# A change to a kernel

A Trainium2 kernel in raw Bass. Each change is traced through the code before it is run; then its result is given, and at the end why.

## The inputs

From the reference program:

~~~python
kernel_name = 'mk_macaron_d1_jaxref_r2_626f07'
~~~

The reference program's inputs, by name, type and shape:

~~~text
L0_attn_x: float32 [2, 2048, 1024]
L0_attn_w_attn: float32 [3072, 1024]
L0_attn_w_o: float32 [1024, 1024]
L0_ffn_in_gamma: float32 [1024]
L0_ffn_in_beta: float32 [1024]
L0_ffn_agg_w: float32 [1024, 1024]
L0_ffn_agg_b: float32 [1024]
L0_ffn_pn_gamma: float32 [1024]
L0_ffn_pn_beta: float32 [1024]
L0_ffn_d1_w: float32 [1024, 4096]
L0_ffn_d1_b: float32 [4096]
L0_ffn_d2_w: float32 [4096, 1024]
L0_ffn_d2_b: float32 [1024]
L0_ffn_bc_w: float32 [1024, 1024]
L0_ffn_bc_b: float32 [1024]
L0_ffn_gate_w: float32 [1024, 1024]
L0_ffn_gate_b: float32 [1024]
L0_ffn_out_gamma: float32 [1024]
L0_ffn_out_beta: float32 [1024]
~~~

## The kernel

This version passes the check below. Parts that the changes do not touch are left out, as marked.

~~~python
from dataclasses import dataclass
import concourse.bass as bass
from concourse import mybir
F32 = mybir.dt.float32
F16 = mybir.dt.float16
BF16 = mybir.dt.bfloat16
I32 = mybir.dt.int32
ALU = mybir.AluOpType
ACT = mybir.ActivationFunctionType
AX_X = mybir.AxisListType.X
P = 128
BANK = 512
B, T, D, H = 2, 2048, 1024, 4096
KD, KH = D // P, H // P
NT = T // P
TILES = B * NT
HALVES = D // BANK
GROUP = 2
GROUPS = TILES // GROUP
PER = BANK // P
PARTS = 3
PE_COLS = 32
K_STEPS = 4
EPS_OUTER = 1e-5
EPS_FFN = 1e-6
TOKEN_SCALE = 1024.0
QUERY_SCALE = 2.0 ** -20
VALUE_SCALE = 2.0 ** -19
EXPONENT_BITS = 0x7F800000
WEIGHT_TOP = 8192.0
TINY = 2.0 ** -100
NEVER = 3.0e38
GROUP_OF = [(b, g) for g in reversed(range(NT // GROUP)) for b in range(B)]
TILE_OF = [b * NT + g * GROUP + i for b, g in GROUP_OF for i in range(GROUP)]
ORDER_3 = sorted(range(TILES), key=lambda tile: TILE_OF.index(tile) + 5 * (tile % GROUP == 0))
X_RING, PAIR_RING, GATE_RING, FOLD_RING, ROW_RING = 3, 2, 2, 2, 3
PREP_RING, XS_RING, X3_RING, H3_RING, GATE3_RING, PAIR3_RING = 2, 3, 8, 5, 3, 3
PRODUCT_BANKS, TURN_BANKS = 4, 2
STAT_RING = 4
FOLD_SIZES = [2] + [1] * (KD - 2)
FOLD_FROM = [sum(FOLD_SIZES[:j]) for j in range(len(FOLD_SIZES))]
EARLY, LATE = 12, 3
SLACK = 2
LIGHT = {"t_" + kind: 1.2 for kind in (
    "vectors", "rows", "rows_turn", "slack", "mean", "var", "scales", "sums", "sums_turn", "gelu", "parts", "out")}
LIGHT.update(t_high=0.7, t_low=0.7)
SHARE = {"t_unit": 2.0}
ROWS_REST = 6
VECTOR_ROWS, BIAS_ROWS, THOUGHT_ROWS = range(3)
V_IN_G, V_IN_B, V_AGG_B, V_PN_G, V_PN_B, V_D2_B, V_BC_B = range(7)
@dataclass
class Think:
    kind: str
    info: tuple
    fetch: list
    pe: int = 0
    dve: int = 0
    act: int = 0
    pool: int = 0
    whole: int = 0
    tops: int = 0
    unit: int = 0
RAISES = {
    "rows": (0, 0, 0, 0, 0, 0, 0), "slack": (0, 0, 0, 0, 0, 0, 0), "vectors": (2, 2, 0, 0, 0, 0, 0),
    "rows_turn": (1, 1, 0, 0, 0, 0, 0), "mean": (1, 1, 0, 0, 0, 0, 0), "var": (1, 2, 0, 1, 0, 0, 0),
    "whole": (0, 0, 0, 0, 1, 0, 0), "whole_top": (0, 0, 0, 0, 1, 1, 0), "scales": (0, 1, 0, 0, 0, 0, 0),
# ... lines 67 to 72 left out
SCALED = KD * COLS_1 + KH
# ... lines 74 to 91 left out
FOR_LOADS, FOR_SPLITS, FOR_FIRST = [0, 1, 2, 3], [4, 5, 6, 7], [8, 9]
UNIT_SLOTS = 10
LOW3_AT, PAIR3_AT, SQUARES3_AT = (6, 4, 0), (7, 5, 1), 2
class Thoughts:
    def __init__(self):
# ... lines 97 to 104 left out
        self.think(1)
        self.at_start = []
        for n, load in enumerate(self.loads):
            if load.before is None:
                self.at_start.append(n)
            else:
                self.by_use[self.use_of(load.before)].fetch.append(n)
    def use_of(self, owner):
        kind, n = owner
        if kind == "split":
            return ("unit", self.splits[n].unit)
        load = self.loads[n]
        return ({"whole": "whole", "top": "whole", "keep": "low", "pair": "unit"}[load.how], load.used)
    def take(self, slot, owner):
        before, self.taken[slot] = self.taken.get(slot), owner
        return before
# ... lines 121 to 137 left out
    def how(tau, step, matrix, pair):
        if matrix in ("agg", "bc"):
            return "whole"
        if tau == 0:
            return ("top", "whole" if pair % 2 else "keep", "whole" if pair % 2 else "pair")[min(step, 2)]
        return "keep" if step == 0 and pair % 2 else "pair"
# ... lines 144 to 146 left out
        def rest(times=SLACK):
            raw.extend([("slack",)] * times)
        def norm(source, dest, eps, gamma, beta):
            raw.append(("mean", source))
            rest()
            raw.append(("var", source, dest, eps, gamma, beta))
            rest()
# ... lines 154 to 180 left out
        def finished(turn):
            rest(SLACK + tau)
            raw.append(turn)
            rest()
# ... lines 185 to 213 left out
        first = next(i for i, s in enumerate(raw) if s[0] == "unit" or tau and s[0] == "pair")
# ... lines 215 to 230 left out
    def put_splits(self, tau, pair):
        for kind in ("high", "low"):
            for n in pair:
                self.put(tau, [(kind, n)])
# ... lines 235 to 249 left out
THOUGHTS = Thoughts()
LOADS, SPLITS = THOUGHTS.loads, THOUGHTS.splits
SCALED_BY = THOUGHTS.by_use["scales"].dve + 1
STORE_2 = len(SPLITS) // 2
STORE_OF = {(LOADS[s.load].matrix, LOADS[s.load].k, LOADS[s.load].c): n for n, s in enumerate(SPLITS)}
def paced(main, other, pace, counted=None):
    other, made, due = list(other), [], 0.0
    for piece in main:
        made.append(piece)
        if counted is None or piece[0] in counted:
            due += pace
            while due >= 1.0:
                due -= 1.0
                if other:
                    made.append(other.pop(0))
    return made + other
FIRST_PASS = [0.0, 2.4, 1.2] + [3.6] * (KD - 3)
def time_of(piece):
    if piece[:3] == ("fold", "qk", 0):
        return FIRST_PASS[piece[3]]
    if piece[0] == "fold":
        return (1.83 if piece[1] == "qk" else 1.28) * FOLD_SIZES[piece[2]]
    return {"turn": 0.55, "wo_turn": 0.55, "gate": 1.71, "q": 2.67, "v": 1.71, "score": 1.75, "collect": 1.3}[piece[0]]
# ... lines 273 to 289 left out
def plan_fold(m):
    out = []
    for j, size in enumerate(FOLD_SIZES):
        for e in range(KD):
            out.append(("fold", m, j, e))
            if e == 4 and j:
                out.extend(("fold_store", m, FOLD_FROM[j - 1] + i) for i in range(FOLD_SIZES[j - 1]))
    return out
# ... lines 298 to 317 left out
def plan_prep(n):
    out = []
    for i in range(GROUP):
        u = n * GROUP + i
        out += [("prep_norm", u), ("prep_h", u), ("rest",), ("prep_beta", u), ("prep_y", u), ("rest",), ("prep_x1", u),
                ("prep_stats", u), ("rest",), ("x1_store", u), ("prep_h1", u), ("rest",), ("prep_low", u),
                ("group_turn", u)]
    return out
def plan_value(n, i, h):
    return [("v", n, i, h, third) for third in range(3)] + [("v_low", n, i, h)]
# ... lines 328 to 336 left out
    def values(*order):
        made = []
        for i, h in order:
            more = plan_value(n, i, h)
            made = made[:-1] + more[:2] + [made[-1]] + more[2:] if made else more
        return made
# ... lines 343 to 347 left out
def collects_of(n):
    b, g = GROUP_OF[n]
    t0, t1 = n * GROUP, n * GROUP + 1
    out = []
    if n >= B:
        after = (n - B) * GROUP
        out.append((after, after, t1))
    out.append((t1, t1, t0))
    if g == 0:
        out.append((t0, t0, None))
    return out
COLLECTS = [(n, *c) for n in range(GROUPS) for c in collects_of(n)]
COLLECT_OF = {u: c for c, (_, u, _, _) in enumerate(COLLECTS)}
LAST_TOKENS = [COLLECT_OF[TILE_OF.index(b * NT + NT - 1)] for b in range(B)]
def plan_attention(n, values):
    out = [("x1_fetch", c) for c, (at, *_) in enumerate(COLLECTS) if at == n]
    out += [("score", n, 1, third) for third in range(3)] + [("score_high", n, 1), ("score", n, 0, 0), ("score_low", n, 1)]
    out += [("score", n, 0, third) for third in (1, 2)] + [("score_high", n, 0), values[0], ("score_low", n, 0)] + values[1:]
    for c, (at, *_) in enumerate(COLLECTS):
        if at == n:
            out += [("collect", c, 0), ("collect", c, 1), ("x2_stats", c)]
    return out
def plan_prepare_3():
    out = [("x3", 0), ("x3", 1), ("load_3",)]
    for n in range(2):
        out += [("h3", n), ("rest",), ("low_3", n), ("turn_3", n)]
        if n == 0:
            out.append(("publish", 1))
    return out + [("x3", 2), ("x3", 3)]
def plan_stage_2(first, last):
    out = []
    for n in range(first, last):
        out += [("prep_fetch", n + 1)]
        products, values = plan_products(n)
        out += paced(products + plan_attention(n, values), plan_prep(n + 1), 1.3, PE_PIECES)
    return out
def plan_last_group():
    n = GROUPS - 1
    products, values = plan_products(n)
    attention = plan_attention(n, values)
    fetches = [piece for piece in attention if piece[0] == "x1_fetch"]
    at = products.index(("q", n, KD - 1)) + 1
    rest = products[at:] + [piece for piece in attention if piece not in fetches]
    return products[:at] + fetches, paced(rest, plan_prepare_3(), 0.8, PE_PIECES)
# ... lines 392 to 417 left out
PE_PIECES = {"fold", "turn", "gate", "wo_turn", "q", "v", "score", "collect"}
def rounded_ahead(m, fetches):
    out = [("round", m, 0)]
    for k in range(KD):
        out += ([("round", m, k + 1)] if k + 1 < KD else []) + [("split", m, k)] + fetches[k:k + 1]
    return out
def split_side(m):
    out = [("side_high", m, 0)]
    for e in range(KD):
        out += ([("side_high", m, e + 1)] if e + 1 < KD else []) + [("side_low", m, e)]
    return out
# ... lines 429 to 465 left out
    before = [(kind, u) for kind in ("prep_norm", "prep_beta") for u in range(GROUP)]
# ... lines 467 to 479 left out
PLAN = whole_plan()
# ... lines 481 to 496 left out
BANK_AT = {key: n for n, key in enumerate(k for piece in PLAN for k in opened_banks(piece))}
TURN_AT = {piece: n for n, piece in enumerate(
    p for p in PLAN if p[0] in ("turn", "wo_turn", "scale_a"))}
SPLIT_TURN_AT = {piece: n for n, piece in enumerate(
    p for p in PLAN if p[0] == "turn")}
MOMENT_AT = {piece: n for n, piece in enumerate(
    p for p in PLAN if p[0] in ("norm", "prep_y", "prep_stats", "x2_stats", "sum_3"))}
SPLIT_AT = {piece: n for n, piece in enumerate(p for p in PLAN if p[0] == "split")}
SCALE_AT = {piece[1]: n for n, piece in enumerate(p for p in PLAN if p[0] == "scale_b")}
class Tally:
    def __init__(self, sem):
        self.sem, self.n = sem, 0
    def up(self):
        self.n += 1
        return self.sem
def macaron_kernel(nc, x, w_attn, w_o, in_gamma, in_beta, agg_w, agg_b, pn_gamma, pn_beta,
# ... lines 513 to 516 left out
    def dram(name, shape):
        return nc.dram_tensor(name, shape, F32, kind="Internal").ap()
# ... lines 519 to 522 left out
    row_dram = dram("row_scratch", [B * KD, P])
    wq, wk, wv = (w_attn[i * D:(i + 1) * D, :] for i in range(3))
    def sbuf(name, shape, dtype=F32):
        return nc.alloc_sbuf_tensor(name, shape, dtype)
    product_banks = nc.alloc_psum_tensor("product_banks", [P, PRODUCT_BANKS, BANK], F32)
    turn_banks = nc.alloc_psum_tensor("turn_banks", [P, TURN_BANKS, BANK], F32)
    thought_acc = nc.alloc_psum_tensor("thought_acc", [P, BANK], F32)
    thought_turn = nc.alloc_psum_tensor("thought_turn", [P, BANK], F32)
# ... lines 531 to 538 left out
    thought_units = sbuf("thought_units", [P, len(FOR_LOADS + FOR_SPLITS), D])
    wide_a, wide_b = sbuf("wide_a", [P, KD, D]), sbuf("wide_b", [P, KD, D])
    thought, centred, squares = (sbuf(n, [P, B, KD]) for n in ("thought", "centred", "squares"))
    t_small = sbuf("t_small", [P, 3, B])
# ... lines 543 to 547 left out
    narrow_in, narrow_hidden = sbuf("narrow_in", [P, KD, PARTS * B]), sbuf("narrow_hidden", [P, KH, PARTS * B])
    t_wide = sbuf("t_wide", [P, BANK])
    vectors = sbuf("vectors", [P, P])
    d1_bias = sbuf("d1_bias", [P, KH])
    scale_stat = {m: sbuf(f"scale_stat_{m}", [P, KD + 3]) for m in SCALE_AT}
# ... lines 553 to 571 left out
    bias_3 = gate_arena[:, 0, :]
    x3_slots = pg_slots + [wide_b[:, i, :] for i in range(X3_RING - PREP_RING)]
    h3_slots = [tile_at(i) for i in (12, 3, 8, 9, 4)]
    low3_slots, pair3_slots = ([thought_units[:, i, :] for i in places] for places in (LOW3_AT, PAIR3_AT))
# ... lines 576 to 581 left out
    def as_pair(ap):
        return ap.bitcast(F16).rearrange("p (h k t) -> p h k t", h=2, k=KD)
    def as_group(ap):
        return ap.rearrange("p a d -> p (a d)").bitcast(F16).rearrange("p (h k t) -> p h k t", h=2, k=KD)
    def halves_of(wide):
        v = wide[:, :, :].rearrange("p k d -> p (k d)").bitcast(F16).rearrange("p (h k d) -> p h k d", h=2, k=KD)
        return v[:, 0], v[:, 1]
    group_of = lambda n: as_group(first_groups[n] if n < 2 else group_slots[n % 2])
    gate_high, gate_low = halves_of(gate_arena)
    qk_high, qk_low = halves_of(wide_a)
    vo_high, vo_low = halves_of(wide_b)
    fold_side = {"wv": wide_b, "wo": wide_a}
    spare = {"wv": [key_weights[:, :, :, :].rearrange("p i s t -> p (i s t)"), row_slots[0]], "wo": row_slots[1:]}
    fold_parts = lambda m, e: in_parts(fold_side[m][:, e - 2, :] if e >= 2 else spare[m][e])
    split_into = {"gate": (gate_high, gate_low), "qk": (qk_high, qk_low), "vo": (vo_high, vo_low)}
    rows_of = lambda m, k: gate_row_slots[k] if m == "gate" else row_slots[
        (KD + (0 if m == "qk" else KD) + k) % ROW_RING]
    queries = gate_arena[:, 4:8, :].rearrange("p i d -> p (i d)").bitcast(F16).rearrange(
        "p (i h k t) -> p i h k t", h=2, k=KD, t=P)
    query_place = lambda u: 0 if u % GROUP else 1 + (u // GROUP) % 3
    value_parts = lambda u: in_parts(v1_slot if u % GROUP else v0_slots[(u // GROUP) % 3])
    weights_place = lambda u: 0 if u % GROUP else 1 + (u // GROUP) % 3
    weights_of = lambda u, side: in_parts(key_weights[:, weights_place(u), side, :])
    def scores_of(n, i):
        t0, t1 = n * GROUP, n * GROUP + 1
        if i == 0:
            found = [(t0, 0, keep_own), (t1, 1, keep_prev)]
        else:
            found = [(t1, 0, keep_own)]
            if n >= B:
                found.append(((n - B) * GROUP, 1, keep_prev))
        return sorted(found, key=lambda f: query_place(f[0]))
    sem = nc.alloc_semaphore
    ring = lambda name, n: [sem(f"{name}{i}") for i in range(n)]
    constants, zeroed = sem("constants"), sem("zeroed")
    q_piece, k_piece = ring("dma_q_piece", KD), ring("dma_k_piece", KD)
    unit_in, parts_out = ring("dma_unit", UNIT_SLOTS), ring("dma_parts_out", len(FOR_SPLITS))
    vectors_in, d1_bias_in, rows_in = sem("dma_vectors"), sem("dma_d1_bias"), sem("dma_thought_in")
    row_out, thought_row_in = sem("dma_row_out"), sem("dma_thought_row")
    gate_row_in, row_in = ring("dma_gate_row", KD), ring("dma_row", ROW_RING)
    bias_in, params_in = sem("dma_bias"), sem("dma_params")
    gate_saved, gate_loaded = sem("dma_gate_saved"), sem("dma_gate_loaded")
    x_in, gate_out = ring("dma_x", X_RING), ring("dma_gate_out", GATE_RING)
    fold_out = ring("dma_fold_out", FOLD_RING)
    px_in, pg_in, x1_out = (ring(n, PREP_RING) for n in ("dma_px", "dma_pg", "dma_x1_out"))
    xs_in, x2_out = ring("dma_xs", XS_RING), ring("dma_x2_out", XS_RING)
    group_in, pair3_in = ring("dma_group", GROUP), ring("dma_pair3", PAIR3_RING)
    x3_in, out_out = ring("dma_x3", X3_RING), ring("dma_out", X3_RING)
    product_full, product_out = sem("product_full"), ring("product_out", PRODUCT_BANKS)
    turn_full, turn_out = sem("turn_full"), ring("turn_out", TURN_BANKS)
    rounded = sem("rounded")
    largest = {m: sem(f"largest_{m}") for m in SCALE_AT}
    side_high, side_split = ({m: sem(f"{name}_{m}") for m in ("wv", "wo")} for name in ("side_high", "side_split"))
    top_found = sem("top_found")
    high_made, split_done = sem("high_made"), sem("split_done")
    scale_made = sem("scale_made")
    moments_made, rstd_made = sem("moments_made"), sem("rstd_made")
# ... lines 639 to 646 left out
    mean3_made, squared_3 = sem("mean3_made"), sem("squared_3")
    t_pe, t_dve, t_act, t_pool = (sem(f"thought_{n}") for n in ("pe", "dve", "act", "pool"))
    whole_used, unit_used = sem("whole_used"), sem("unit_used")
    tops_found = [sem("tops_found_act"), sem("tops_found_dve")]
    unit_high, unit_low = sem("unit_high"), sem("unit_low")
    act_own_sem, dve_own_sem, pool_own_sem = sem("act_own"), sem("dve_own"), sem("pool_own")
    VALUE_AT = {piece[1:]: n for n, piece in enumerate(p for p in PLAN if p[0] == "v_low")}
    SCORE_AT = {piece[1:]: n for n, piece in enumerate(p for p in PLAN if p[0] == "score_low")}
# ... lines 655 to 658 left out
    def await_turned(eng, key):
        at = TURN_AT[key]
        eng.wait_ge(turn_out[at % TURN_BANKS], at // TURN_BANKS + 1)
    def await_free(eng, key):
        at = BANK_AT[key]
        if at >= PRODUCT_BANKS:
            eng.wait_ge(product_out[at % PRODUCT_BANKS], at // PRODUCT_BANKS)
    def await_out(eng, key):
        at = BANK_AT[key]
        eng.wait_ge(product_out[at % PRODUCT_BANKS], at // PRODUCT_BANKS + 1)
    def out_of(key):
        return product_out[BANK_AT[key] % PRODUCT_BANKS]
    vector_of = lambda v, b: vectors[:, (v * B + b) * KD:(v * B + b + 1) * KD]
    def await_unit(eng, n):
        eng.wait_ge(unit_in[LOADS[n].slot], 16 * LOADS[n].turn)
    def await_stored(eng, n):
        eng.wait_ge(parts_out[n % len(FOR_SPLITS)], 16 * (n // len(FOR_SPLITS) + 1))
# ... lines 676 to 685 left out
            eng.wait_ge(unit_used, LOADS[n].used + 1)
        else:
            eng.wait_ge(unit_low, LOADS[n].used + 1)
    def await_thoughts(eng, slot):
        await_left(eng, THOUGHTS.taken[slot])
    def sync_program():
        sp = nc.sync
        def fetch_unit(n):
            load = LOADS[n]
            if load.before is not None:
                await_left(sp, load.before)
            if load.how == "pair":
                stored = STORE_OF[load.matrix, load.k, load.c]
                await_stored(sp, stored)
                source = parts_dram[stored * P:(stored + 1) * P, :]
            else:
                w = {"agg": agg_w, "d1": d1_w, "d2": d2_w, "bc": bc_w}[load.matrix]
                source = w[load.k * P:(load.k + 1) * P, load.c * D:(load.c + 1) * D]
            sp.dma_start(unit_at(load.slot), source).then_inc(unit_in[load.slot], 16)
        for kind, *a in PLAN:
            if kind == "start":
                for e in range(2):
                    sp.dma_start(wide_b[:, e, :], wq[e * P:(e + 1) * P, :]).then_inc(q_piece[e], 16)
                    sp.dma_start(wide_a[:, e, :], wk[e * P:(e + 1) * P, :]).then_inc(k_piece[e], 16)
                sp.wait_ge(zeroed, 1)
                names = (in_gamma, in_beta, agg_b, pn_gamma, pn_beta, d2_b, bc_b)
                for v, vec in enumerate(names):
                    for b in range(B):
                        at = (v * B + b) * KD
                        sp.dma_start(t_wide[at:at + KD, 0:P], vec.rearrange("(k p) -> k p", p=P)).then_inc(
                            vectors_in, 16)
                sp.dma_start(t_wide[0:KH, BIAS_ROWS * P:(BIAS_ROWS + 1) * P],
                             d1_b.rearrange("(k p) -> k p", p=P)).then_inc(d1_bias_in, 16)
                for b in range(B):
                    sp.dma_start(t_wide[b * KD:(b + 1) * KD, THOUGHT_ROWS * P:(THOUGHT_ROWS + 1) * P],
                                 x[b, T - 1, :].rearrange("(k p) -> k p", p=P)).then_inc(rows_in, 16)
                for e in range(2, KD):
                    sp.dma_start(wide_b[:, e, :], wq[e * P:(e + 1) * P, :]).then_inc(q_piece[e], 16)
                    sp.dma_start(wide_a[:, e, :], wk[e * P:(e + 1) * P, :]).then_inc(k_piece[e], 16)
                    fetch_unit(THOUGHTS.at_start[e - 2])
                for n in THOUGHTS.at_start[KD - 2:]:
                    fetch_unit(n)
                sp.dma_start(bias_1, gate_b.partition_broadcast(P)).then_inc(bias_in, 16)
            elif kind == "gate_rows":
                for k in range(KD):
                    sp.dma_start(gate_row_slots[k], gate_w[k * P:(k + 1) * P, :]).then_inc(gate_row_in[k], 16)
            elif kind == "wo_rows":
                n, = a
                if n < ROW_RING:
                    sp.wait_ge(split_done, SPLIT_AT[("split", "gate", X_RING - 1 + n)] + 1)
                else:
                    sp.wait_ge(turn_full, TURN_AT[("wo_turn", n - ROW_RING, 1)] + 1)
                sp.dma_start(row_slots[n % ROW_RING], w_o[n * P:(n + 1) * P, :]).then_inc(row_in[n % ROW_RING], 16)
            elif kind == "wv_piece":
                n, = a
                sp.wait_ge(product_full, BANK_AT[("fold", "qk", KD - 1, 1)] + 1)
                sp.dma_start(wide_b[:, n, :], wv[n * P:(n + 1) * P, :]).then_inc(q_piece[n], 16)
            elif kind == "fold_store":
                m, d = a
                for h in range(HALVES):
                    await_out(sp, ("fold", m, d, h))
                sp.dma_start(fold_dram[m][d * P:(d + 1) * P, :], fold_slots[d % FOLD_RING]).then_inc(
                    fold_out[d % FOLD_RING], 16)
            elif kind == "fold_rows":
                m, k = a
                at = KD + (0 if m == "qk" else KD) + k
                before = at - ROW_RING
                if k < ROW_RING and m == "qk":
                    sp.wait_ge(product_full, BANK_AT[("fold", "vo", KD - 1, 1)] + 1)
                if before < KD:
                    sp.wait_ge(turn_full, TURN_AT[("wo_turn", before, 1)] + 1)
                else:
                    was = ("qk", before - KD) if before < 2 * KD else ("vo", before - 2 * KD)
                    sp.wait_ge(split_done, SPLIT_AT[("split", *was)] + 1)
                stored = KD // FOLD_RING * (0 if m == "qk" else 1) + k // FOLD_RING + 1
                sp.wait_ge(fold_out[k % FOLD_RING], 16 * stored)
                sp.dma_start(row_slots[at % ROW_RING], fold_dram[m][k * P:(k + 1) * P, :]).then_inc(
# ... lines 763 to 782 left out
            elif kind == "t_rows" and a[0].info[0] == 1:
                sp.wait_ge(t_dve, a[0].dve)
                sp.wait_ge(row_out, 16)
                for b in range(B):
                    c = LAST_TOKENS[b]
                    await_out(sp, ("collect", c, 0))
                    await_out(sp, ("collect", c, 1))
                    sp.dma_start(t_wide[b * KD:(b + 1) * KD, THOUGHT_ROWS * P:(THOUGHT_ROWS + 1) * P],
                                 xs_slots[c % XS_RING][P - 1:P, :].rearrange("o (k p) -> o k p", p=P)).then_inc(
                        rows_in, 16)
# ... lines 793 to 797 left out
            elif kind == "t_out":
                t, = a
                sp.wait_ge(t_dve, t.dve + 1)
                sp.dma_start(row_dram, t_wide[0:B * KD, 0:P]).then_inc(row_out, 16)
            elif kind == "publish":
                tau, = a
# ... lines 804 to 806 left out
                else:
                    for slot in FOR_FIRST:
                        await_left(sp, THOUGHTS.taken[slot])
                sp.dma_start(thought_row[:, :, :].rearrange("p b d -> p (b d)"),
                             row_dram.rearrange("k p -> (k p)").partition_broadcast(P)).then_inc(thought_row_in, 16)
# ... lines 812 to 827 left out
            elif kind == "group_turn":
# ... lines 829 to 836 left out
                else:
                    for slot in FOR_SPLITS:
                        await_left(sp, THOUGHTS.first_left[slot])
                sp.dma_start_transpose(
                    group_of(n).rearrange("p h k t -> p (h k) t")[:, :, i * P:(i + 1) * P],
# ... lines 842 to 869 left out
            elif kind == "load_3":
                sp.wait_ge(product_full, BANK_AT[("q", GROUPS - 1, KD - 2)] + 1)
                sp.wait_ge(gate_saved, 16 * KD)
                sp.dma_start(wide_a[:, :, :].rearrange("p k d -> p (k d)"), gate_pair_dram).then_inc(gate_loaded, 16)
                sp.wait_ge(product_full, tokens_read(GROUPS - 2))
                sp.dma_start(bias_3, gate_b.partition_broadcast(P)).then_inc(bias_in, 16)
# ... lines 876 to 901 left out
            if kind[:2] == "t_":
                for n in a[0].fetch:
                    fetch_unit(n)
        for s in range(X3_RING):
            sp.wait_ge(out_out[s], 16 * (TILES // X3_RING))
    def tensor_program():
        pe = nc.tensor
        def third_of_product(bank, third, left, right):
            for n in range(third * KD, (third + 1) * KD):
                k, (i, j) = n // 3, ((0, 0), (0, 1), (1, 0))[n % 3]
                mm = pe.matmul(bank, left(i, k), right(j, k), start=(n == 0), stop=(n == 3 * KD - 1))
            return mm
        def turn_half(source, key):
            at = TURN_AT[key]
            if at >= TURN_BANKS:
                pe.wait_ge(turn_out[at % TURN_BANKS], at // TURN_BANKS)
            for s in range(PER):
                k = key[-1] * PER + s
                mm = pe.transpose(turn_ap(key)[:, s * P:(s + 1) * P], source[:, k * P:(k + 1) * P], identity[:, :])
            mm.then_inc(turn_full, 1)
        for kind, *a in PLAN:
            if kind == "start":
                pe.wait_ge(constants, 1)
                pe.wait_ge(zeroed, 1)
            elif kind == "fold":
                m, j, e = a
                keys = [("fold", m, FOLD_FROM[j] + i, h) for i in range(FOLD_SIZES[j]) for h in range(HALVES)]
                if j == 0:
                    if m == "qk":
                        pe.wait_ge(q_piece[e], 16)
                        pe.wait_ge(k_piece[e], 16)
                    else:
                        pe.wait_ge(side_split["wv"], e + 1)
                        pe.wait_ge(side_split["wo"], e + 1)
                for key in keys:
                    d, h = key[2:]
                    if e == 0:
                        await_free(pe, key)
                    if m == "qk":
                        mm = pe.matmul(bank_ap(key), wide_b[:, e, d * P:(d + 1) * P],
                                       wide_a[:, e, h * BANK:(h + 1) * BANK], start=(e == 0), stop=(e == KD - 1))
                    else:
                        for n, (i, j) in enumerate(((0, 0), (0, 1), (1, 0))):
                            mm = pe.matmul(bank_ap(key), fold_parts("wv", e)[:, i, d * P:(d + 1) * P],
                                           fold_parts("wo", e)[:, j, h * BANK:(h + 1) * BANK], start=(e == n == 0),
                                           stop=(e == KD - 1 and n == PARTS - 1))
                    if e == KD - 1:
                        mm.then_inc(product_full, 1)
            elif kind == "scale_a":
                m, = a
                at = TURN_AT[(kind, m)]
                if at >= TURN_BANKS:
                    pe.wait_ge(turn_out[at % TURN_BANKS], at // TURN_BANKS)
                pe.wait_ge(top_found, SCALE_AT[m] + 1)
                pe.matmul(turn_ap((kind, m))[:, 0:1], mean_maker[:, :], scale_stat[m][:, KD:KD + 1], start=True,
                          stop=True).then_inc(turn_full, 1)
# ... lines 958 to 1040 left out
                for side, other in enumerate(values):
                    for n, (i, j) in enumerate(((0, 0), (0, 1), (1, 0))):
                        mm = pe.matmul(bank_ap(key), weights_of(u, side)[:, i],
                                       value_parts(other)[:, j, h * BANK:(h + 1) * BANK], start=(side == n == 0),
                                       stop=(side == len(values) - 1 and n == PARTS - 1))
                mm.then_inc(product_full, 1)
            elif kind == "gate_3":
                n, h, third = a
                key = ("gate_3", n, h)
                if third == 0:
                    await_free(pe, key)
                    if h == 0:
                        pe.wait_ge(pair3_in[n % PAIR3_RING], 16 * (n // PAIR3_RING + 1))
                        if n == 0:
                            pe.wait_ge(gate_loaded, 16)
                pair, cols = as_pair(pair3_slots[n % PAIR3_RING]), slice(h * BANK, (h + 1) * BANK)
                mm = third_of_product(bank_ap(key), third, lambda i, k: pair[:, i, k, :],
                                      lambda j, k: (qk_high, qk_low)[j][:, k, cols])
                if third == 2:
                    mm.then_inc(product_full, 1)
            elif kind == "t_vectors":
                for block, ready, value in ((VECTOR_ROWS, vectors_in, 16 * 7 * B), (BIAS_ROWS, d1_bias_in, 16)):
                    pe.wait_ge(ready, value)
                    if block:
                        pe.wait_ge(t_dve, 1)
                    pe.transpose(thought_turn[:, 0:P], t_wide[:, block * P:(block + 1) * P],
                                 identity[:, :]).then_inc(t_pe, 1)
            elif kind == "t_rows_turn":
                t, = a
                pe.wait_ge(rows_in, 16 * B * (t.info[0] + 1))
                pe.wait_ge(t_dve, t.dve)
                pe.transpose(thought_turn[:, 0:P], t_wide[:, THOUGHT_ROWS * P:(THOUGHT_ROWS + 1) * P],
                             identity[:, :]).then_inc(t_pe, 1)
            elif kind in ("t_mean", "t_var"):
                t, = a
                source = thought if kind == "t_mean" else squares
                pe.wait_ge(t_dve, t.dve)
                pe.matmul(thought_turn[:, 0:B * KD], mean_maker[:, :],
                          source[:, :, :].rearrange("p b k -> p (b k)"), start=True, stop=True).then_inc(t_pe, 1)
            elif kind in ("t_whole", "t_whole_top", "t_unit", "t_pair"):
                t, = a
                _, both, matrix, pair, first, last = t.info
                if first:
                    pe.wait_ge(t_dve, t.dve)
                    if matrix == "d2":
                        pe.wait_ge(t_act, t.act)
# ... lines 1087 to 1091 left out
                if kind in ("t_whole", "t_whole_top"):
                    values = narrow_hidden if matrix == "d2" else narrow_in
                    for i in range(2):
                        unit = unit_at(LOADS[both[i]].slot)
                        for h in range(HALVES):
                            at = PE_COLS * (2 * i + h)
                            mm = pe.matmul(thought_acc[at:at + PARTS * B, :], values[:, pair[i][0], :],
                                           unit[:, h * BANK:(h + 1) * BANK], start=first, stop=last)
                    mm.then_inc(whole_used, 1)
                else:
                    for part in range(2):
                        for i in range(2):
                            unit = parts_at((SPLITS if kind == "t_unit" else LOADS)[both[i]].slot)
                            value = thought_parts[:, scaled_at(matrix, *pair[i]) % KH, :]
                            for h in range(HALVES):
                                at = PE_COLS * (2 * i + h)
                                mm = pe.matmul(thought_acc[at:at + PARTS * B, :], value,
                                               unit[:, part, h * BANK:(h + 1) * BANK], start=first and part == 0,
                                               stop=last and part == 1)
                    mm.then_inc(unit_used, 1)
            elif kind == "t_sums_turn":
                t, = a
                pe.wait_ge(t_dve, t.dve)
                for s in range(PER):
                    mm = pe.transpose(thought_turn[:, s * P:(s + 1) * P], t_wide[:, s * P:(s + 1) * P],
                                      identity[:, :])
                mm.then_inc(t_pe, 1)
            elif kind == "t_out":
                t, = a
                pe.wait_ge(t_dve, t.dve)
                pe.matmul(thought_turn[0:B * KD, 0:P], spread[:, :, :].rearrange("p b k -> p (b k)"),
                          identity[:, :], start=True, stop=True).then_inc(t_pe, 1)
    def scalar_program():
        act = nc.scalar
        own = Tally(act_own_sem)
        def round_half(key, high):
            act.wait_ge(turn_full, TURN_AT[key] + 1)
            tiles = slice(key[-1] * PER, (key[-1] + 1) * PER)
            act.activation(high[:, tiles], turn_ap(key).rearrange("p (k t) -> p k t", t=P), ACT.Copy,
                           scale=TOKEN_SCALE).then_inc(rounded, 1)
        for kind, *a in PLAN:
            if kind == "fold" and a[2] == KD - 1:
                m, j, _ = a
                for i in range(FOLD_SIZES[j]):
                    d = FOLD_FROM[j] + i
                    at = (0 if m == "qk" else KD) + d
                    if at >= FOLD_RING:
                        act.wait_ge(fold_out[d % FOLD_RING], 16 * (at // FOLD_RING))
                        was = ("qk", at - FOLD_RING) if at - FOLD_RING < KD else ("vo", at - FOLD_RING - KD)
                        act.wait_ge(largest[was[0]], was[1] + 1)
                    for h in range(HALVES):
                        key = ("fold", m, d, h)
                        act.wait_ge(product_full, BANK_AT[key] + 1)
                        act.activation(fold_slots[d % FOLD_RING][:, h * BANK:(h + 1) * BANK], bank_ap(key), ACT.Copy,
                                       scale=1.0 if m == "qk" else inverse["wo"][:, :]).then_inc(out_of(key), 1)
                    if m == "qk":
                        for h in range(HALVES):
                            await_out(act, ("fold", m, d, h))
# ... lines 1150 to 1152 left out
            elif kind == "round":
# ... lines 1154 to 1156 left out
                else:
                    at = KD + (0 if m == "qk" else KD) + k
                    act.wait_ge(row_in[at % ROW_RING], 16 * (at // ROW_RING + 1))
                if k == 0:
# ... lines 1161 to 1165 left out
            elif kind == "wo_turn":
                n, h = a
                if n == 0 and h == 0:
                    act.wait_ge(product_full, BANK_AT[("fold", "qk", KD - 1, 1)] + 1)
                at = TURN_AT[(kind, n, h)]
                act.wait_ge(turn_full, at + 1)
# ... lines 1172 to 1293 left out
            elif kind == "t_high":
# ... lines 1295 to 1297 left out
                at = scaled_at(load.matrix, load.k, load.c)
                act.wait_ge(t_dve, SCALED_BY)
                await_unit(act, split.load)
                if split.before is not None:
# ... lines 1302 to 1306 left out
            elif kind == "t_gelu":
                t, = a
                act.wait_ge(t_dve, t.dve)
                act.activation(narrow_hidden[:, :, 0], hidden[:, 0, :], ACT.Gelu).then_inc(own.up(), 1)
                act.wait_ge(own.sem, own.n)
                act.activation(narrow_hidden[:, :, 1], hidden[:, 1, :], ACT.Gelu).then_inc(t_act, 1)
    def vector_program():
# ... lines 1314 to 1333 left out
        def split_half(key, high, low):
            dve.wait_ge(rounded, SPLIT_TURN_AT[key] + 1)
            tiles = slice(key[-1] * PER, (key[-1] + 1) * PER)
            dve.scalar_tensor_tensor(out=low[:, tiles], in0=turn_ap(key).rearrange("p (k t) -> p k t", t=P),
                                     scalar=TOKEN_SCALE, in1=high[:, tiles], op0=ALU.mult,
                                     op1=ALU.subtract).then_inc(turn_out[TURN_AT[key] % TURN_BANKS], 1)
        def scaled_gate(key, res, bias):
            dve.wait_ge(product_full, BANK_AT[key] + 1)
            cols = slice(key[2] * BANK, (key[2] + 1) * BANK)
            dve.scalar_tensor_tensor(out=res[:, cols], in0=bank_ap(key), scalar=inverse["gate"][:, :],
                                     in1=bias[:, cols], op0=ALU.mult, op1=ALU.add).then_inc(out_of(key), 1)
        for kind, *a in PLAN:
            if kind == "start":
                dve.memset(mean_maker[:, :], 1.0 / D).then_inc(own.up(), 1)
                dve.memset(minus_half[:, :], -0.5).then_inc(own.up(), 1)
                dve.memset(narrow_in[:, :, :], 0.0).then_inc(own.up(), 1)
                dve.memset(narrow_hidden[:, :, :], 0.0).then_inc(own.up(), 1)
                dve.memset(thought_acc[:, :], 0.0).then_inc(own.up(), 1)
                dve.wait_ge(own.sem, own.n)
                dve.memset(t_wide[:, :], 0.0).then_inc(zeroed, 1)
            elif kind == "gate_max":
                k, = a
                dve.wait_ge(gate_row_in[k], 16)
                dve.tensor_reduce(scale_stat["gate"][:, k:k + 1], gate_row_slots[k], AX_X, ALU.max,
                                  apply_absolute_value=True).then_inc(largest["gate"], 1)
            elif kind == "top":
                m, k = a
                if m == "wv":
                    dve.wait_ge(q_piece[k], 32)
                elif k == 0:
                    await_turned(dve, ("wo_turn", KD - 1, 0))
                    await_turned(dve, ("wo_turn", KD - 1, 1))
                dve.tensor_reduce(scale_stat[m][:, k:k + 1], fold_side[m][:, k, :], AX_X, ALU.max,
                                  apply_absolute_value=True).then_inc(largest[m], 1)
            elif kind == "side_low":
                m, e = a
                dve.wait_ge(side_high[m], e + 1)
                if e >= 2:
                    dve.wait_ge(side_split[m], e - 1)
                dve.scalar_tensor_tensor(out=fold_parts(m, e)[:, 1], in0=fold_side[m][:, e, :],
                                         scalar=scale_stat[m][:, KD + 2:KD + 3], in1=fold_parts(m, e)[:, 0],
                                         op0=ALU.mult, op1=ALU.subtract).then_inc(side_split[m], 1)
            elif kind == "fold" and a[2] == KD - 1:
                m, j, _ = a
                for d in range(FOLD_FROM[j], FOLD_FROM[j] + FOLD_SIZES[j]):
                    for h in range(HALVES):
                        await_out(dve, ("fold", m, d, h))
                    dve.tensor_reduce(scale_stat[m][:, d:d + 1], fold_slots[d % FOLD_RING], AX_X, ALU.max,
                                      apply_absolute_value=True).then_inc(largest[m], 1)
            elif kind == "scale_a":
# ... lines 1384 to 1431 left out
            elif kind == "score_scale":
                dve.wait_ge(scale_made, len(SCALE_AT))
                dve.scalar_tensor_tensor(out=score_scale[:, :], in0=inverse["qk"][:, :],
                                         scalar=1.0 / (QUERY_SCALE * TOKEN_SCALE * P),
                                         in1=scale_stat["norm"][:, KD + 2:KD + 3], op0=ALU.mult,
# ... lines 1437 to 1600 left out
                dve.tensor_scalar(st[:, 2:3], st[:, 1:2], 1.0 / D, EPS_FFN, ALU.mult, ALU.add).then_inc(moments_made, 1)
            elif kind == "beta_3":
                n, = a
                xb = x3_slots[n % X3_RING]
                dve.wait_ge(h3_made, n + 1)
                dve.tensor_tensor(xb, xb, half_beta[:, :], ALU.add).then_inc(beta_added, 1)
            elif kind == "end_3":
                n, = a
                hb, xb = h3_slots[n % H3_RING], x3_slots[n % X3_RING]
                at = MOMENT_AT[("sum_3", n)]
                st = stats[at % STAT_RING]
                dve.wait_ge(squared_3, n + 1)
                dve.scalar_tensor_tensor(out=hb, in0=hb, scalar=st[:, 3:4], in1=half_gamma[:, :],
                                         op0=ALU.add, op1=ALU.mult).then_inc(own.up(), 1)
                dve.wait_ge(own.sem, own.n)
                dve.wait_ge(rstd_made, at + 1)
                dve.wait_ge(beta_added, TILES + n + 1)
                dve.scalar_tensor_tensor(out=xb, in0=hb, scalar=st[:, 4:5], in1=xb, op0=ALU.mult,
                                         op1=ALU.add).then_inc(ended_3, 1)
            elif kind == "t_vectors":
                dve.wait_ge(t_pe, 1)
                dve.tensor_copy(vectors[:, 0:7 * B * KD], thought_turn[:, 0:7 * B * KD]).then_inc(t_dve, 1)
                dve.wait_ge(t_pe, 2)
                dve.tensor_copy(d1_bias[:, :], thought_turn[:, 0:KH]).then_inc(t_dve, 1)
            elif kind == "t_rows_turn":
                t, = a
                dve.wait_ge(t_pe, t.pe + 1)
                dve.tensor_copy(thought[:, :, :].rearrange("p b k -> p (b k)"), thought_turn[:, 0:B * KD]).then_inc(
                    t_dve, 1)
            elif kind == "t_mean":
                t, = a
                sums = thought_turn[:, 0:B * KD].rearrange("p (b k) -> p b k", b=B)
                dve.wait_ge(t_pe, t.pe + 1)
                dve.tensor_reduce(t_small[:, 0, :], sums, AX_X, ALU.add).then_inc(own.up(), 1)
                dve.wait_ge(own.sem, own.n)
                for b in range(B):
                    dve.tensor_scalar(centred[:, b, :], thought[:, b, :], t_small[:, 0, b:b + 1], None,
                                      ALU.subtract).then_inc(own.up(), 1)
                dve.wait_ge(own.sem, own.n)
                dve.tensor_tensor(squares[:, :, :], centred[:, :, :], centred[:, :, :], ALU.mult).then_inc(t_dve, 1)
            elif kind == "t_var":
                t, = a
                _, _, dest, eps, gamma, beta = t.info
                sums = thought_turn[:, 0:B * KD].rearrange("p (b k) -> p b k", b=B)
                dve.wait_ge(t_pe, t.pe + 1)
                dve.tensor_reduce(t_small[:, 1, :], sums, AX_X, ALU.add).then_inc(own.up(), 1)
                dve.wait_ge(own.sem, own.n)
                dve.tensor_scalar(t_small[:, 1, :], t_small[:, 1, :], eps, None, ALU.add).then_inc(t_dve, 1)
                dve.wait_ge(t_pool, t.pool + 1)
                for b in range(B):
# ... lines 1651 to 1662 left out
                    else:
                        made.then_inc(t_dve, 1)
            elif kind == "t_whole_top":
                _, both, matrix, pair, *_ = a[0].info
# ... lines 1667 to 1670 left out
            elif kind == "t_scales":
# ... lines 1672 to 1684 left out
                dve.wait_ge(own.sem, own.n)
                dve.tensor_scalar(exponent, exponent, 1.0 / (2.0 * WEIGHT_TOP), None, ALU.mult).then_inc(t_dve, 1)
            elif kind == "t_parts":
                t, = a
                _, matrix = t.info
                dve.wait_ge(t_dve, t.dve)
                if matrix == "d2":
                    dve.wait_ge(t_act, t.act)
                for b in range(B):
                    if matrix == "d1":
                        value = narrow_in[:, :, b].unsqueeze(1).to_broadcast([P, COLS_1, KD])
                        scaled, inv = (v.rearrange("p (c k) -> p c k", c=COLS_1) for v in (
                            hidden[:, b, :], unit_inverse[:, 0:KH]))
                    else:
                        value, scaled, inv = narrow_hidden[:, :, b], hidden[:, b, :], unit_inverse[:, KH:2 * KH]
                    dve.tensor_tensor(scaled, value, inv, ALU.mult).then_inc(own.up(), 1)
                left = hidden[:, :, :].rearrange("p b k -> p k b")
                parts = thought_parts[:, :, :].rearrange("p k (i b) -> p i k b", b=B)
                for i in range(PARTS - 1):
# ... lines 1704 to 1708 left out
                    else:
                        dve.tensor_tensor(parts[:, i + 1], left, parts[:, i], ALU.subtract).then_inc(t_dve, 1)
            elif kind == "t_low":
                _, n = a[0].info
# ... lines 1713 to 1719 left out
            elif kind == "t_sums":
                t, = a
                dve.wait_ge(whole_used, t.whole)
                dve.wait_ge(unit_used, t.unit)
                dve.tensor_copy(t_wide[:, :], thought_acc[:, :]).then_inc(t_dve, 1)
            elif kind == "t_sums_turn":
                t, = a
# ... lines 1727 to 1733 left out
                if finish == "d1":
                    cols = slice(c * KD, (c + 2) * KD)
                    for b in range(B):
# ... lines 1737 to 1740 left out
                        else:
                            made.then_inc(t_dve, 1)
                else:
                    dve.tensor_tensor(squares[:, :, :], part_sums[:, :, 0, :], part_sums[:, :, 1, :], ALU.add).then_inc(
# ... lines 1745 to 1747 left out
                    for b in range(B):
                        made = dve.tensor_tensor(dest[:, b, :], squares[:, b, :], vector_of(bias, b), ALU.add)
                        if b == B - 1 and finish in ("agg", "bc"):
                            made.then_inc(t_dve, 1)
                        else:
                            made.then_inc(own.up(), 1)
                    if finish not in ("agg", "bc"):
                        dve.wait_ge(own.sem, own.n)
                        made = dve.tensor_tensor(thought[:, :, :], thought[:, :, :], squares[:, :, :], ALU.add)
                        if finish == "step":
                            made.then_inc(t_dve, 1)
                        else:
                            made.then_inc(own.up(), 1)
                            dve.wait_ge(own.sem, own.n)
                            dve.tensor_copy(narrow_in[:, :, 0:B].rearrange("p k b -> p b k"),
                                            thought[:, :, :]).then_inc(t_dve, 1)
            elif kind == "t_out":
                t, = a
                dve.wait_ge(t_pe, t.pe + 1)
                dve.tensor_copy(t_wide[0:B * KD, 0:P], thought_turn[0:B * KD, 0:P]).then_inc(t_dve, 1)
    def gpsimd_program():
        pool = nc.gpsimd
        own = Tally(pool_own_sem)
        def rstd(key, to):
            st = stats[MOMENT_AT[key] % STAT_RING]
            pool.wait_ge(moments_made, MOMENT_AT[key] + 1)
            return pool.tensor_tensor(to, st[:, 2:3], minus_half[:, 0:1], ALU.pow)
        def normalisers(key, to):
            st = stats[MOMENT_AT[key] % STAT_RING]
            rstd(key, to[:, 0:1]).then_inc(own.up(), 1)
            pool.wait_ge(own.sem, own.n)
            pool.tensor_tensor(to[:, 1:2], st[:, 3:4], to[:, 0:1], ALU.mult).then_inc(rstd_made, 1)
        for kind, *a in PLAN:
# ... lines 1781 to 1805 left out
            elif kind == "t_var":
                t, = a
                pool.wait_ge(t_dve, t.dve + 1)
                pool.tensor_tensor(t_small[:, 2, :], t_small[:, 1, :], minus_half[:, 0:B], ALU.pow).then_inc(t_pool, 1)
    sync_program()
# ... lines 1811 to 1814 left out
_INS = ['x', 'w_attn', 'w_o', 'in_gamma', 'in_beta', 'agg_w', 'agg_b', 'pn_gamma', 'pn_beta', 'd1_w', 'd1_b',
        'd2_w', 'd2_b', 'bc_w', 'bc_b', 'gate_w', 'gate_b', 'out_gamma', 'out_beta']
def kernel(**inputs):
# ... lines 1818 to 1823 left out
    for name in _INS:
# ... lines 1825 to 1827 left out
        args.append(nc.dram_tensor(f"in_{name}", a.shape, _mybir.dt.from_np(a.dtype), kind="ExternalInput").ap())
    shape = inputs["L0_attn_x"].shape
    args.append(nc.dram_tensor("out_0", shape, _mybir.dt.float32, kind="ExternalOutput").ap())
# ... lines 1831 to 1834 left out
~~~

## The check

Each version is built for the chip and then run in the instruction-level simulator with its race detector on. The run must end, and the outputs must be finite and agree with the reference within bounds. A version can fail by a data race, a semaphore race, a deadlock, NaN or inf, wrong values, a read of memory that it has not written, or a refusal by the build. The simulator fills memory that was never written with NaN and refuses most reads of bytes that still belong to an earlier tile. The race detector takes semaphore waits and drains, with what follows from them, as order. Queue order serves between TensorE's matmuls and transposes, except in the row-tile case below; on another engine it does not order a compute instruction's write after an earlier compute instruction's read, whatever the distance. It also counts as data races, when nothing orders them, two engines on one PSUM bank and 32-partition quadrant, reads included; two matmuls from different row tiles of one tiling mode into one bank and quadrant; and two Pool instructions in which different Q7 cores both read or both write the same 16 partitions, the cores being counted from each operand's start partition. A wait on an engine's compute instruction covers its earlier compute instructions. Most reads of SBUF or PSUM bytes last written under another tensor's name are refused, padding included.

## Change 1, to the kernel above

~~~diff
--- before.py
+++ after.py
@@ -39,6 +39,8 @@
 STAT_RING = 4
 FOLD_SIZES = [2] + [1] * (KD - 2)
 FOLD_FROM = [sum(FOLD_SIZES[:j]) for j in range(len(FOLD_SIZES))]
+EARLY_PASSES = 2
+EARLY_COLS = FOLD_FROM[EARLY_PASSES] * P
 EARLY, LATE = 12, 3
 SLACK = 2
 LIGHT = {"t_" + kind: 1.2 for kind in (
@@ -704,27 +706,31 @@
             sp.dma_start(unit_at(load.slot), source).then_inc(unit_in[load.slot], 16)
         for kind, *a in PLAN:
             if kind == "start":
-                for e in range(2):
-                    sp.dma_start(wide_b[:, e, :], wq[e * P:(e + 1) * P, :]).then_inc(q_piece[e], 16)
+                first = 3
+                def fetch_sides(e):
+                    sp.dma_start(wide_b[:, e, 0:EARLY_COLS], wq[e * P:(e + 1) * P, 0:EARLY_COLS]).then_inc(
+                        q_piece[e], 16)
                     sp.dma_start(wide_a[:, e, :], wk[e * P:(e + 1) * P, :]).then_inc(k_piece[e], 16)
+                for e in range(first):
+                    fetch_sides(e)
                 sp.wait_ge(zeroed, 1)
                 names = (in_gamma, in_beta, agg_b, pn_gamma, pn_beta, d2_b, bc_b)
                 for v, vec in enumerate(names):
-                    for b in range(B):
-                        at = (v * B + b) * KD
-                        sp.dma_start(t_wide[at:at + KD, 0:P], vec.rearrange("(k p) -> k p", p=P)).then_inc(
-                            vectors_in, 16)
+                    sp.dma_start(t_wide[v * KD:(v + 1) * KD, 0:P], vec.rearrange("(k p) -> k p", p=P)).then_inc(
+                        vectors_in, 16)
                 sp.dma_start(t_wide[0:KH, BIAS_ROWS * P:(BIAS_ROWS + 1) * P],
                              d1_b.rearrange("(k p) -> k p", p=P)).then_inc(d1_bias_in, 16)
                 for b in range(B):
                     sp.dma_start(t_wide[b * KD:(b + 1) * KD, THOUGHT_ROWS * P:(THOUGHT_ROWS + 1) * P],
                                  x[b, T - 1, :].rearrange("(k p) -> k p", p=P)).then_inc(rows_in, 16)
-                for e in range(2, KD):
-                    sp.dma_start(wide_b[:, e, :], wq[e * P:(e + 1) * P, :]).then_inc(q_piece[e], 16)
-                    sp.dma_start(wide_a[:, e, :], wk[e * P:(e + 1) * P, :]).then_inc(k_piece[e], 16)
-                    fetch_unit(THOUGHTS.at_start[e - 2])
-                for n in THOUGHTS.at_start[KD - 2:]:
+                for e in range(first, KD):
+                    fetch_sides(e)
+                    fetch_unit(THOUGHTS.at_start[e - first])
+                for n in THOUGHTS.at_start[KD - first:]:
                     fetch_unit(n)
+                for e in range(KD):
+                    sp.dma_start(wide_b[:, e, EARLY_COLS:D], wq[e * P:(e + 1) * P, EARLY_COLS:D]).then_inc(
+                        q_piece[e], 16)
                 sp.dma_start(bias_1, gate_b.partition_broadcast(P)).then_inc(bias_in, 16)
             elif kind == "gate_rows":
                 for k in range(KD):
@@ -933,6 +939,8 @@
                     else:
                         pe.wait_ge(side_split["wv"], e + 1)
                         pe.wait_ge(side_split["wo"], e + 1)
+                if (m, j) == ("qk", EARLY_PASSES):
+                    pe.wait_ge(q_piece[e], 32)
                 for key in keys:
                     d, h = key[2:]
                     if e == 0:
@@ -1059,7 +1067,7 @@
                 if third == 2:
                     mm.then_inc(product_full, 1)
             elif kind == "t_vectors":
-                for block, ready, value in ((VECTOR_ROWS, vectors_in, 16 * 7 * B), (BIAS_ROWS, d1_bias_in, 16)):
+                for block, ready, value in ((VECTOR_ROWS, vectors_in, 16 * 7), (BIAS_ROWS, d1_bias_in, 16)):
                     pe.wait_ge(ready, value)
                     if block:
                         pe.wait_ge(t_dve, 1)
@@ -1359,7 +1367,7 @@
             elif kind == "top":
                 m, k = a
                 if m == "wv":
-                    dve.wait_ge(q_piece[k], 32)
+                    dve.wait_ge(q_piece[k], 48)
                 elif k == 0:
                     await_turned(dve, ("wo_turn", KD - 1, 0))
                     await_turned(dve, ("wo_turn", KD - 1, 1))
@@ -1619,7 +1627,9 @@
                                          op1=ALU.add).then_inc(ended_3, 1)
             elif kind == "t_vectors":
                 dve.wait_ge(t_pe, 1)
-                dve.tensor_copy(vectors[:, 0:7 * B * KD], thought_turn[:, 0:7 * B * KD]).then_inc(t_dve, 1)
+                turned = thought_turn[:, 0:7 * KD].rearrange("p (v k) -> p v k", k=KD)
+                dve.tensor_copy(vectors[:, 0:7 * B * KD].rearrange("p (v b k) -> p v b k", b=B, k=KD),
+                                turned.unsqueeze(2).to_broadcast([P, 7, B, KD])).then_inc(t_dve, 1)
                 dve.wait_ge(t_pe, 2)
                 dve.tensor_copy(d1_bias[:, :], thought_turn[:, 0:KH]).then_inc(t_dve, 1)
             elif kind == "t_rows_turn":
~~~

### Trace

Step 1, the hunks in order.
- Constants: `EARLY_PASSES = 2` and `EARLY_COLS = FOLD_FROM[EARLY_PASSES] * P`.
- SP start: each `wq` piece is cut into an early DMA (columns 0:EARLY_COLS) and a late DMA (EARLY_COLS:D), both into `wide_b[:, e, ...]` and both incrementing `q_piece[e]`. Three pieces go before the `zeroed` wait. The 14 vector loads become 7, at rows `v * KD`. The late DMAs come after the thought units and before `bias_1`.
- TensorE fold: an added `pe.wait_ge(q_piece[e], 32)` at pass 2 of "qk".
- TensorE `t_vectors`: the total becomes 16 * 7.
- VectorE `top`: the wait for "wv" goes from 32 to 48.
- VectorE `t_vectors`: the copy from `thought_turn` to `vectors` becomes a broadcast copy.

Step 2, the constants. D = 1024 and P = 128, so KD = 8. `FOLD_SIZES` is [2,1,1,1,1,1,1] and `FOLD_FROM` is [0,2,3,4,5,6,7]. `FOLD_FROM[2]` is 3, so EARLY_COLS = 384. Pass 0 has d = 0 and 1 (columns 0:256), pass 1 has d = 2 (256:384), pass 2 has d = 3 (384:512), and pass 6 has d = 7 (896:1024). Passes 0 and 1 read only early columns, and pass 2 is the first to touch late ones. The split is at the right column.

Step 3, the fetch loops. `first = 3`, so e = 0, 1, 2 go before `sp.wait_ge(zeroed, 1)`. Then e = 3 takes `at_start[0]`, e = 5 takes `at_start[2]` and e = 7 takes `at_start[4]`; the tail is `at_start[KD - first:]`, that is from index 5. Every unit is fetched once. The late loop covers e = 0..7, columns 384:1024, 640 wide. Together 384 + 640 = 1024, so every byte of `wide_b` gets written, with no overlap. The 2-D operands keep 128 partitions and unit-step rows. Nothing is left unwritten here.

Step 4, are late columns read before they land? In pass 2 the loop runs `pe.wait_ge(q_piece[e], 32)` for each e before the matmul on `wide_b[:, e, d * P:(d + 1) * P]`. Two DMAs add 16 each, and the third increment on `q_piece[e]` is from `wv_piece`, which first waits `sp.wait_ge(product_full, BANK_AT[("fold", "qk", KD - 1, 1)] + 1)`. That last fold follows the PE wait at 32 for every e, so the third increment cannot fill in for the others. 32 therefore means both parts have landed. Passes 3 to 6 come later on TensorE. The late read is covered.

Step 5, are early columns covered by the wait at 16? The lines are, in pass 0:
`pe.wait_ge(q_piece[e], 16)` and `pe.wait_ge(k_piece[e], 16)`.
Increments on `q_piece[0]`: the early DMA `wide_b[:, 0, 0:384]` adds 16, and the late DMA `wide_b[:, 0, 384:1024]` adds 16. For the wait at 16 to mean "early landed", the late DMA must not be able to increment before that wait has been passed. Which line on SP would hold it? After the early DMA for e = 0, SP meets `sp.wait_ge(zeroed, 1)`, raised by VectorE's `t_wide` memset, which says nothing of the early DMA. It then issues the vectors, `d1_bias`, rows, the remaining sides and the thought units. In `fetch_unit`, the wait `await_left(sp, load.before)` is made only when `load.before is not None`, and `at_start` holds just the loads with `before` None. A "pair" load would also wait in `await_stored`, but that concerns `parts_out`, not `q_piece`. So no printed line orders the late DMA of piece e after the early DMA of e, or after TensorE's wait.

Step 6, does the queue itself order them? Both are issued from SP. The Trainium skill's DMA page says completion is not FIFO per issuing engine: each DMA runs on up to 16 SDMA engines that finish on their own, each posting +1. It gives this very case: two DMAs in flight on one semaphore let a wait for the first one's count pass on the second one's early increments. With k = 16 for 128 partitions, `q_piece[7]` can read 16 as, say, 13 from the early DMA and 3 from the late one, while part of columns 0:384 is still in flight. For e = 7 the late DMA is only several unit fetches and seven other late DMAs behind, so both can be outstanding. The check takes semaphore waits and drains, with what follows from them, as order, and the SP queue does not order these two DMAs' increments. The wait at 16 can thus be met by different increments, for every e from 0 to 7. This is a finding.

Step 7, did the code before have the same shape? Before, `q_piece[e]` took one +16 at start and the next from `wv_piece`, which waited until the whole "qk" fold had consumed the first. The two were ordered through TensorE; the change loses this between its first two increments. `k_piece[e]` still has one increment, so its wait is sound.

Step 8, the `top` wait. 16 early, 16 late and 16 from `wv_piece` give 48. All three must land, and 48 is the full total, so any mix is fine. The weights under `wide_b` are overwritten only after the fold's end, by the wait quoted in step 4. Other readers of `q_piece` in left-out lines, if any, cannot be judged.

Step 9, the vector rows. v = 0 lands in rows 0:8, v = 3 in 24:32, v = 6 in 48:56. Rows 56:128 keep the zeros of `dve.memset(t_wide[:, :], 0.0).then_inc(zeroed, 1)`, so the transpose of 128 rows reads only written bytes. `vectors_in` gets 7 * 16 = 112 and the wait is for 112, the total, so the many DMAs on one semaphore do no harm here.

Step 10, the broadcast copy. `thought_turn[:, 0:56]` viewed as [P,7,8], unsqueezed at 2 and broadcast, is [P,7,2,8] with a step of 0 on b. The destination is `vectors[:, 0:112]` as (v b k), matching `vector_of`'s `(v * B + b) * KD`. Source column v*8+k is vector v, element k*128+p. Values are the same as before. It is a single PSUM input in fp32 on VectorE, with dims of 7, 2 and 8 after the partitions. It waits `t_pe` 1 before, and the next transpose waits `t_dve` 1 after. Sound.

Step 11, could anything hang? SP's start waits only on `zeroed`, which VectorE raises after its own memsets. The wait at 32 depends on late DMAs that SP issues without further conditions. No cycle shows.

Step 12, weighing. Layout, columns, totals and the broadcast hold. The fault is the shared `q_piece[e]`: early and late DMAs unordered, with an intermediate wait at 16. It exists on every schedule as a missing order and is met in pass 0 of the first fold. Values in the simulator might well come out right, and the unordered read of `wide_b` could also be reported as a data race, but the wait whose count either DMA can fill is the direct form. The forecast is a semaphore race.

Verdict before the run: it fails with a semaphore race (chance of passing: 16 in 100).

### Result

The version failed with a semaphore race.

~~~text
SemaphoreRace: SP (I-84) increments semaphore 102:dma_q_piece0 from 16 to 32 and is not ordered after PE (I-2851)'s wait for it >= 16, which can be met by SP (I-49) (incremented it to 16) and also by this update: on hardware the wait may pass after either.
~~~

## Trying a fix

Step 5 found this fault: PE (I-2851) is pass 0's wait on q_piece[0] for 16, SP (I-49) the early DMA and SP (I-84) the late one raising it from 16 to 32. The late columns need a separate count; one semaphore waited for at its total of 16 * KD supplies it.

~~~diff
--- before.py
+++ after.py
@@ -618,4 +618,5 @@
     constants, zeroed = sem("constants"), sem("zeroed")
     q_piece, k_piece = ring("dma_q_piece", KD), ring("dma_k_piece", KD)
+    q_late = sem("dma_q_late")
     unit_in, parts_out = ring("dma_unit", UNIT_SLOTS), ring("dma_parts_out", len(FOR_SPLITS))
     vectors_in, d1_bias_in, rows_in = sem("dma_vectors"), sem("dma_d1_bias"), sem("dma_thought_in")
@@ -731,5 +732,5 @@
                 for e in range(KD):
                     sp.dma_start(wide_b[:, e, EARLY_COLS:D], wq[e * P:(e + 1) * P, EARLY_COLS:D]).then_inc(
-                        q_piece[e], 16)
+                        q_late, 16)
                 sp.dma_start(bias_1, gate_b.partition_broadcast(P)).then_inc(bias_in, 16)
             elif kind == "gate_rows":
@@ -940,6 +941,6 @@
                         pe.wait_ge(side_split["wv"], e + 1)
                         pe.wait_ge(side_split["wo"], e + 1)
-                if (m, j) == ("qk", EARLY_PASSES):
-                    pe.wait_ge(q_piece[e], 32)
+                if (m, j, e) == ("qk", EARLY_PASSES, 0):
+                    pe.wait_ge(q_late, 16 * KD)
                 for key in keys:
                     d, h = key[2:]
@@ -1368,5 +1369,5 @@
                 m, k = a
                 if m == "wv":
-                    dve.wait_ge(q_piece[k], 48)
+                    dve.wait_ge(q_piece[k], 32)
                 elif k == 0:
                     await_turned(dve, ("wo_turn", KD - 1, 0))
~~~

Each q_piece[e] now gets 16 from the early DMA and 16 from wv_piece, which follows the whole "qk" fold and so PE's wait. The wait for q_late asks for all 128 that it ever gets, so no update can stand in for another. The top wait returns to 32, or it would hang. New risks are one more semaphore against the limit, whose use is partly in left-out lines, and a fault that the first one hid. Chance of passing: 90 in 100.

The patched version passed the check.

The pass confirms that a separate count for the late columns removes the race, and that 32 suffices at `top`; the patched version was not run on a chip. The patch cures the fault. It gives up the wait per piece: pass 2 now starts only when all eight late parts have landed, not piece by piece. The four edits ran together, so none is proven alone. The printed lines show no other place to mend.

## Why change 1 failed

The message says that on hardware the wait may pass after either update. The rule behind it is on the Trainium skill's DMA page: completion is not FIFO per issuing engine, and a count below the total in flight does not say which bytes landed. So a chip could pass the wait with early columns still in flight; how often was not measured. In the kernel before, the second increment came from `wv_piece`, behind the last "qk" fold's `product_full`.

The trace in hindsight. The trace's forecast was right. Step 5 decided it, by finding no line on SP that orders the late DMA after TensorE's wait; step 6 supplied the completion rule and step 7 the protection lost. One sentence of step 5 is too strict: it says that the late DMA must not be able to increment before the wait has been passed. An order after the early DMA's landing would also do, as the last sentence of step 5 allows; neither order is there. The result settles step 12's doubt between two reports: the wait itself was named, not the read of `wide_b`. The patched version keeps the constants, fetch loops, vector rows and broadcast copy of steps 2, 3, 9 and 10, and it passed, which supports their closings in the simulator. Step 8 left readers of `q_piece` in left-out lines open; the printed waits alone explain the message.

To carry over. When one DMA is cut into two that keep the same semaphore, check every wait that asks for one part's count alone: unless the second DMA is issued only after that wait has passed, or only after the first DMA's full count has arrived, either can fill its count.
